# A change to a kernel

A Trainium2 kernel in raw Bass. Each change is traced through the code before it is run; then its result is given, and at the end why.

## The inputs

From the reference program:

~~~python
kernel_name = 'mk_lm_tower_d1_tok_ids256_r4_29c906'
~~~

The reference program's inputs, by name, type and shape:

~~~text
x: int32 [8, 512]
L0_tok_token_emb: float32 [8000, 64]
L0_tok_instr_emb: float32 [1024, 64]
L0_tok_arg_emb: float32 [1024, 64]
L0_tok_gamma: float32 [64]
L0_tok_beta: float32 [64]
L0_attn_Wcq: float32 [64, 96]
L0_attn_q_norm_w: float32 [96]
L0_attn_Wq_nope: float32 [96, 512]
L0_attn_Wq_rope: float32 [96, 1024]
L0_attn_Wckv: float32 [64, 32]
L0_attn_kv_norm_w: float32 [32]
L0_attn_Wk_nope: float32 [32, 512]
L0_attn_Wv: float32 [32, 512]
L0_attn_Wk_rope: float32 [64, 64]
L0_attn_W_imp: float32 [64, 1]
L0_attn_Wsel_k: float32 [64, 1536]
L0_attn_Wsel_v: float32 [64, 512]
L0_attn_Wwin_k: float32 [64, 1536]
L0_attn_Wwin_v: float32 [64, 512]
L0_attn_Wgate: float32 [64, 3]
L0_attn_Wproj: float32 [512, 64]
L0_ffn_router_w: float32 [8, 64]
L0_ffn_w1: float32 [8, 64, 64]
L0_ffn_b1: float32 [8, 64]
L0_ffn_w2: float32 [8, 64, 64]
L0_ffn_b2: float32 [8, 64]
~~~

## The kernel

This version passes the check below. Parts that the changes do not touch are left out, as marked.

~~~python
import concourse.bass as bass
from concourse import mybir
from contextlib import ExitStack
B, T, C = 8, 512, 64
P = 128
NT = T // P
TILES = B * NT
NH, NOPE, ROPE, VD = 16, 32, 64, 32
HD = NOPE + ROPE
CQ, CKV = 96, 32
KEEP = 128
QW = NOPE + ROPE + NOPE
LAT = CQ + CKV + ROPE
LATP = LAT + NOPE
NE = 8
# ... lines 16 to 24 stand in the diff
        "L0_attn_Wsel_k", "L0_attn_Wsel_v", "L0_attn_Wwin_k", "L0_attn_Wwin_v", "L0_attn_Wgate",
        "L0_attn_Wproj", "L0_ffn_router_w", "L0_ffn_w1", "L0_ffn_b1", "L0_ffn_w2", "L0_ffn_b2"]
def tower(nc, d, out):
    fp32, bf16, fp16, i32 = mybir.dt.float32, mybir.dt.bfloat16, mybir.dt.float16, mybir.dt.int32
    ALU, ACT, AX = mybir.AluOpType, mybir.ActivationFunctionType, mybir.AxisListType
    ds = bass.ds
    ctx = ExitStack()
    with ctx:
        def sb(name, shape, dt=fp32):
            return ctx.enter_context(nc.sbuf_tensor(name, shape, dt))
# ... lines 35 to 38 left out
        cst = sb("cst", [P, K_END])
        ident = cst[:, K_ID:K_ID + P]
# ... lines 41 to 47 stand in the diff
        gamma_b = sb("gamma_b", [P, C])
# ... lines 49 to 65 left out
        rwT = sb("rwT", [P, NE])
# ... lines 67 to 77 stand in the diff
        lat_all = sb("lat_all", [P, TILES, LATP])
# ... lines 79 to 85 stand in the diff
        st = sb("st", [P, 6, 2 * TILES])
        vall = sb("vall", [P, 9, NH * VD])
        oT = sb("oT", [P, 4, T])
# ... lines 89 to 97 left out
        lat_b = sb("lat_b", [P, NT, LATP])
        xn_b = sb("xn_b", [P, NT, C])
        xnT_b = sb("xnT_b", [P, T])
# ... lines 101 to 120 left out
        ksT = [sb(f"ksT{i}", [P, KEEP]) for i in range(2)]
# ... lines 122 to 129 left out
        osum = sb("osum", [P, NT, VD])
# ... lines 131 to 138 stand in the diff
        O = ps("O", [P, 512])
        X = ps("X", [P, 512])
        s = {n: sem(n) for n in [
# ... lines 142 to 149 left out
            "scores_ready", "max_ready", "probs_ready", "pT_psum", "pT_hi", "pT_sb", "pv_done", "comb_done",
# ... lines 151 to 157 stand in the diff
            def __init__(self, eng, name):
                self.eng, self.sem, self.n = eng, s[name], 0
            def link(self, ins):
                ins.then_inc(self.sem, 1)
                self.n += 1
                self.eng.wait_ge(self.sem, self.n)
        VBANK = [S[0][:, 0:512], S[0][:, 512:1024], S[1][:, 0:512], S[1][:, 512:1024]]
        ZT = PT[:, 7 * P:8 * P]
        TBANK = [X[0:C, :], S[0][0:C, 0:512]]
        LEAD = ["cq", "k1", "qp0", "qp1", "sel", "kp0", "kp1", "qT0", "kT0", "sT0", "qT1"]
# ... lines 168 to 172 left out
        def xbase(b):
            return b * NX + len(LEAD)
# ... lines 175 to 177 left out
        def _(sp):
            def ld(dst, src, name):
                sp.dma_start(dst, src).then_inc(s[name], 16)
# ... lines 181 to 204 left out
            ld(rwT[0:C], d["c_rwT"], w)
            for c in range(4):
# ... lines 207 to 217 stand in the diff
                sp.dma_start(lat_b[:], lat_all[:, ds(b * NT, NT), :]).then_inc(s["ld_lat"], 16)
                sp.dma_start(xn_b[:], xn_all[:, ds(b * NT * C, NT * C)].rearrange("p (t c) -> p t c", t=NT)).then_inc(s["ld_lat"], 16)
            def load_ranks(b):
                sp.dma_start(rank_b[:], rankT[:, ds(b, 1), :].rearrange("p a t -> p (a t)")).then_inc(s["ld_rank"], 16)
# ... lines 222 to 225 left out
            sp.wait_ge(s["phaseA"], 1)
            load_ranks(0)
            with sp.Fori(0, B - 1) as b:
                sp.wait_ge(s["x_ready"], xbase(b) + x_lead("sel") + 1)
                load_latents(b + 1)
# ... lines 231 to 236 stand in the diff
                sp.dma_start(out_v[ds(b, 1)].rearrange("a p t c -> (a p) t c"),
                             h_all[:, ds(b * NT * C, NT * C)].rearrange("p (t c) -> p t c", t=NT)).then_inc(s["stored"], 16)
            sp.wait_ge(s["stored"], 16 * B)
        @block.gpsimd
        def _(g):
            ch = Chain(g, "pool_chain")
            g.memset(ones[:], 1.0).then_inc(s["kconst"], 1)
            g.memset(wknBD[:], 0.0).then_inc(s["kconst"], 1)
            g.memset(wimp[:], 0.0).then_inc(s["kconst"], 1)
            for i in range(2):
                g.memset(kk[i][:, :, 0:NOPE], 0.0).then_inc(s["kconst"], 1)
            g.memset(lat_all[:, :, LAT:LATP], 0.0).then_inc(s["kconst"], 1)
            for i in range(2):
# ... lines 250 to 255 stand in the diff
                for t in range(NT):
# ... lines 257 to 263 left out
            hf, hb = ROPE // 2, B // 2
# ... lines 265 to 300 left out
                g.tensor_tensor(o_b[:, :, ds(hh * VD, VD)], osum[:], obr[par][:, :, 2, :], ALU.add).then_inc(s["osum_done"], 1)
# ... lines 302 to 313 left out
            rope_k(0, 0, 0, xbase(0) + x_lead("kp0"))
# ... lines 315 to 326 stand in the diff
                split_values(1, b, NH - 1)
# ... lines 328 to 330 left out
                rope_q(1, b + 1, 1, xbase(b + 1) + x_lead("qp1"))
# ... lines 332 to 341 stand in the diff
                return nc.scalar.activation(dst, src, ACT.Copy)
            act.sem_inc(s["x_evac"], 1)
            act.sem_inc(s["probs_ready"], 2)
# ... lines 345 to 382 left out
            def probs(u, t, b, U):
                n1, n2, n3 = kblocks(t)
                par = u % 2
                act.wait_ge(s["max_ready"], U + 1)
                act.wait_ge(s["pT_psum"], U + 1)
                for k, (lo, n) in enumerate(((0, n1), (4 * P, n2), (5 * P, n3))):
# ... lines 389 to 395 stand in the diff
                act.wait_ge(s["pv_done"], U + 1)
                for lo, n in ((0, n1), (4 * P, P + n3)):
# ... lines 398 to 405 stand in the diff
                        evac(kwT[1 - p][:], X[:, 0:T], xb + x_index(0, "kT"))
# ... lines 407 to 410 left out
                    if t == 3 and last < 1:
                        evac(qT[p][:], X[:, 0:T], xb + x_index(0, "qT"))
# ... lines 413 to 425 stand in the diff
            def lead(kinds, i, nxt):
# ... lines 427 to 441 left out
                def attended(c):
                    act.wait_ge(s["oT_psum"], (b - 1) * 4 + c + 1)
                    copy(oT[:, c, :], PT[:, 0:512]).then_inc(s["oT_act"], 1)
# ... lines 445 to 459 left out
            for i in range(7):
                lead(LEAD, i, 0)
# ... lines 462 to 471 stand in the diff
            with act.Fori(0, B - 1) as b:
                heads(b)
# ... lines 474 to 516 stand in the diff
            ch = Chain(dve, "dve_chain")
            L = ch.link
            dve.sem_inc(s["comb_done"], 1)
            dve.sem_inc(s["pT_sb"], 1)
            dve.sem_inc(s["ffn_hs"], 4)
# ... lines 522 to 588 left out
            def bc(ap, shape):
                return ap.to_broadcast(shape)
# ... lines 591 to 598 left out
            def layernorm(dst, src, k, n0=0, n1=TILES):
                n = n1 - n0
                s3, d3, q3 = (x[:, n0 * C:n1 * C].rearrange("p (n c) -> p n c", c=C) for x in (src, dst, scr))
                m = st[:, 4, 0:n]
                L(v.tensor_reduce(m, s3, op=ALU.add, axis=AX.X))
                L(v.tensor_scalar(m, m, 1.0 / C, None, ALU.mult))
                L(v.tensor_tensor(d3, s3, bc(m.unsqueeze(2), [P, n, C]), ALU.subtract))
                L(v.tensor_tensor(q3, d3, d3, ALU.mult))
                L(v.tensor_reduce(st[:, 0, 0:n], q3, op=ALU.add, axis=AX.X))
                ins = v.tensor_scalar(st[:, 0, 0:n], st[:, 0, 0:n], 1.0 / C, 1e-5, ALU.mult, ALU.add)
                ins.then_inc(s["var_ready"], 1)
                rsqrt(n, k)
                return v.tensor_tensor(d3, d3, bc(st[:, 2, 0:n].unsqueeze(2), [P, n, C]), ALU.mult)
# ... lines 612 to 625 left out
                v.tensor_scalar(st[:, 0, TILES:], st[:, 5, TILES:], 1.0 / CKV, 1e-6, ALU.mult, ALU.add).then_inc(s["var_ready"], 1)
# ... lines 627 to 705 left out
                                ALU.mult).then_inc(s["comb_done"], 1)
# ... lines 707 to 713 stand in the diff
                    if nxt is not None and last == 1 and t == 1:
# ... lines 715 to 719 left out
                    if last < 2 or t < 1:
# ... lines 721 to 726 stand in the diff
                        value(b + 1, (t - 2) * 2 + 1)
# ... lines 728 to 732 left out
            def attended(b, c):
                dve.wait_ge(s["oT_psum"], b * 4 + c + 1)
                v.tensor_copy(oT[:, c, :], PT[:, 512:1024]).then_inc(s["oT_dve"], 1)
# ... lines 736 to 738 left out
                v.tensor_tensor(hb, O[:, 0:NT * C], hb, ALU.add).then_inc(s["h_done"], 1)
# ... lines 740 to 756 left out
            split_selected(0, xbase(0) + x_lead("sel"))
# ... lines 758 to 766 stand in the diff
                mark_selected(b + 1)
                nxt = xbase(b + 1) - len(LEAD)
# ... lines 769 to 827 stand in the diff
                    dve.wait_ge(s["ffn_gelu"], b * 4 + c + 1)
# ... lines 829 to 843 stand in the diff
            pe.sem_inc(s["pv_done"], 2)
            pe.sem_inc(s["pT_psum"], 2)
# ... lines 846 to 866 left out
            def transposes(name, sb_name, b_lo=0, b_hi=B, behind_evac=None):
                for b in range(b_lo, b_hi):
                    if b >= 2:
                        pe.wait_ge(s[sb_name], b - 1)
                    for t in range(NT):
                        n_ = (b * NT + t) * C
                        last = tp(TBANK[b % 2][:, t * P:(t + 1) * P], xn_all[:, n_:n_ + C], ident)
                    last.then_inc(s[name], 1)
                    if behind_evac is not None and b >= 1:
                        pe.wait_ge(s[sb_name], b)
                        behind_evac(b - 1)
# ... lines 878 to 963 left out
            def scores(u, t, par, U):
                pe.wait_ge(s["probs_ready"], U + 1)
                z = S[u % 2]
                n1, n2, n3 = kblocks(t)
                q = qT[par][:, t * P:(t + 1) * P]
# ... lines 969 to 979 stand in the diff
                    last = tp(PT[:, lo:lo + P], src[:, lo:lo + P], ident)
                last.then_inc(s["pT_psum"], 1)
            def values(u, t, p, U, first):
                pe.wait_ge(s["pT_sb"], U + 2)
# ... lines 984 to 987 left out
                for k, (blocks, v0) in enumerate((([0, 1, 2, 3][:t + 1], 0), ([4], 8),
# ... lines 989 to 991 left out
                    for j, (i, c, a) in enumerate(parts):
                        last = mm(o, w[:, c, blocks[i] * P:(blocks[i] + 1) * P],
# ... lines 994 to 1000 stand in the diff
# ... lines 1001 to 1011 left out
                    if last < 2 or t < 1:
                        if t == 1:
                            pe.wait_ge(s["x_evac"], xb + x_index(0, "kT") + 2)
# ... lines 1015 to 1021 stand in the diff
                    values(u, t, p, U + t, H)
# ... lines 1023 to 1035 left out
                def attended(c):
                    if c >= 2:
                        pe.wait_ge(s[["oT_act", "oT_dve"][c % 2]], (b - 1) * 2 + 1)
                    for t in range(NT):
                        last = tp(PT[:, (c % 2) * 512 + t * P:(c % 2) * 512 + (t + 1) * P], o_b[:, t, c * P:(c + 1) * P], ident)
                    last.then_inc(s["oT_psum"], 1)
# ... lines 1042 to 1068 left out
            def project(b, H):
                pe.wait_ge(s["comb_done"], H + 1)
                pe.wait_ge(s["oT_act"], b * 2 + 2)
                pe.wait_ge(s["oT_dve"], b * 2 + 2)
                for t in range(NT):
# ... lines 1074 to 1083 stand in the diff
            pe.wait_ge(s["rank_ready"], 1)
# ... lines 1085 to 1094 left out
            with pe.Fori(0, B - 1) as b:
                heads(b)
                nxt = xbase(b + 1) - len(LEAD)
                for p in range(2):
# ... lines 1099 to 1148 stand in the diff
                    if c == 3:
                        last.then_inc(s["ffn_y"], 1)
                    if more:
                        weights(b + 1, c)
            def back(b, first=False):
                pe.wait_ge(s["ffn_yT"], b + 1)
                if not first:
                    pe.wait_ge(s["ffn_out1"], b)
                pe.nop(nofuse=True)
# ... lines 1158 to 1187 stand in the diff
    c[:, K_ID:K_ID + P] = np.eye(P)
# ... lines 1189 to 1193 left out
    for col, tab in ((K_COS, np.cos(ang)), (K_SIN, np.sin(ang))):
        for t in range(5):
# ... lines 1196 to 1202 stand in the diff
        pair[e, e // 2, e % 2] = 1.0
# ... lines 1204 to 1222 left out
~~~

## The check

Each version is built for the chip and then run in the instruction-level simulator with its race detector on. The run must end, and the outputs must be finite and agree with the reference within bounds. A version can fail by a data race, a semaphore race, a deadlock, NaN or inf, wrong values, a read of memory that it has not written, or a refusal by the build. The simulator fills memory that was never written with NaN and refuses most reads of bytes that still belong to an earlier tile. The race detector takes semaphore waits and drains, with what follows from them, as order. Queue order serves between TensorE's matmuls and transposes, except in the row-tile case below; on another engine it does not order a compute instruction's write after an earlier compute instruction's read, whatever the distance. It also counts as data races, when nothing orders them, two engines on one PSUM bank and 32-partition quadrant, reads included; two matmuls from different row tiles of one tiling mode into one bank and quadrant; and two Pool instructions in which different Q7 cores both read or both write the same 16 partitions, the cores being counted from each operand's start partition. A wait on an engine's compute instruction covers its earlier compute instructions. Most reads of SBUF or PSUM bytes last written under another tensor's name are refused, padding included.

## Change 1, to the kernel above

~~~diff
--- before.py
+++ after.py
@@ -16,9 +16,8 @@
 NEXT_ID = 5
 NEG = -3.0e38
 PARTS = [(0, 4), (4, 6), (6, B)]
-PARTS_FFN = [(0, 5), (5, B)]
 PSCALE = 2.0 ** 15
-K_ID, K_MASK, K_COS, K_SIN, K_IOTA, K_TRI, K_END = 0, 128, 384, 704, 1024, 1152, 1216
+K_ID, K_MASK, K_COS, K_SIN, K_IOTA, K_DESC, K_END = 0, 128, 384, 704, 1024, 1152, 1164
 ARGS = ["x", "L0_tok_token_emb", "L0_tok_instr_emb", "L0_tok_arg_emb", "L0_tok_gamma", "L0_tok_beta",
         "L0_attn_Wcq", "L0_attn_q_norm_w", "L0_attn_Wq_nope", "L0_attn_Wq_rope", "L0_attn_Wckv",
         "L0_attn_kv_norm_w", "L0_attn_Wk_nope", "L0_attn_Wv", "L0_attn_Wk_rope", "L0_attn_W_imp",
@@ -41,7 +40,8 @@
         cos5 = cst[:, K_COS:K_COS + 5 * ROPE].rearrange("p (t r) -> p t r", t=5)
         sin5 = cst[:, K_SIN:K_SIN + 5 * ROPE].rearrange("p (t r) -> p t r", t=5)
         iota_row = cst[:, K_IOTA:K_IOTA + P]
-        tri = cst[:, K_TRI:K_TRI + NE * NE].rearrange("p (a b) -> p a b", a=NE)
+        desc = cst[:, K_DESC:K_DESC + NE]
+        mhalf = cst[:, K_DESC + NE:K_DESC + NE + NT]
         mask_w = cst[:, K_MASK:K_MASK + 2 * P]
         mask_c = sb("mask_c", [P, T])
         ones = sb("ones", [P, P])
@@ -67,11 +67,14 @@
         w1 = sb("w1", [P, 2, 2, C])
         w2 = sb("w2", [P, NE // 2, C])
         b1 = sb("b1", [P, NE // 2])
-        b2 = sb("b2", [3 * NE, C])
-        b2_rest = sb("b2_rest", [3 * NE, C])
-        b2_parts = sb("b2_parts", [3 * NE, 3, P], bf16)
-        pairsel_in = sb("pairsel_in", [3 * NE, NE // 2, P])
-        pairsel = sb("pairsel", [3 * NE, NE // 2, P], bf16)
+        b2 = sb("b2", [P, C])
+        b2_rest = sb("b2_rest", [P, C])
+        b2_parts = sb("b2_parts", [P, 3, P], bf16)
+        pairsel_in = sb("pairsel_in", [P, NE // 2, P])
+        pairsel = sb("pairsel", [P, NE // 2, P], bf16)
+        bst = sb("bst", [P, NT, 6])
+        lnmv = sb("lnmv", [P, NT, 2])
+        lnr = sb("lnr", [P, NT])
         h_all = sb("h_all", [P, TILES * C])
         xn_all = sb("xn_all", [P, TILES * C])
         xnT_all = sb("xnT_all", [P, B * T])
@@ -79,7 +82,11 @@
         gl_all = sb("gl_all", [P, TILES, 3])
         gate_all = sb("gate_all", [P, B, 3])
         rankT = sb("rankT", [P, B, NT])
-        cT_all = lat_all[0:3 * NE].rearrange("p n c -> p (n c)")[:, 0:B * T // 2].bitcast(bf16)
+        lat_f = lat_all[:].rearrange("p n c -> p (n c)")
+        cT_all = lat_f[:, 0:3 * T // 2].bitcast(bf16)
+        cparts = lat_f[:, 1024:1024 + 3 * T].rearrange("p (g t k) -> p g t k", g=3, t=NT)
+        cpart_b = lat_f[:, 2560:2560 + TILES * NE // 2].bitcast(bf16).rearrange("p (n e) -> p n e", e=NE)
+        route = [lat_f[:, 3072 + i * TILES * NE:3072 + (i + 1) * TILES * NE].rearrange("p (n e) -> p n e", e=NE) for i in range(6)]
         big = sb("big", [P, 3, TILES * C])
         cur = big[:, 0, :]
         scr = big[:, 1:3, :].rearrange("p a n -> p (a n)")
@@ -131,8 +138,7 @@
         hT = [vall[:, i, :] for i in range(4)]
         hs = [vall[:, 4 + i, :] for i in range(4)]
         yT = vall[0:C, 8, :]
-        cparts = lat_b[:].rearrange("p t c -> p (t c)")[:, 0:TILES * 3 * NE].rearrange("p (n a e) -> p n a e", n=TILES, a=3)
-        cpart_b = lat_all[:].rearrange("p n c -> p (n c)")[:, B * T // 2:B * T // 2 + TILES * NE // 2].bitcast(bf16).rearrange("p (n e) -> p n e", e=NE)
+        logits = lat_f[:, 2816:2816 + TILES * NE]
         y1 = [o_b[:, i, 0:NT * C] for i in range(2)]
         S = [ps(f"S{i}", [P, 1024]) for i in range(2)]
         PT = ps("PT", [P, 1024])
@@ -151,7 +157,8 @@
             "coef_chain", "osum_part", "osum_done",
             "x_ready", "x_evac", "rope_tmp", "rope_q", "rope_k",
             "oT_psum", "oT_act", "oT_dve", "attn_psum", "h_done",
-            "t2_psum", "t2_sb", "rl_psum", "rexp_in", "rexp_out", "comb_ready", "pairsel_ready", "cT_psum", "cT_sb",
+            "ld_ffn", "ln_chain", "ln_stats", "ln_pool", "xn_row", "t2_psum", "t2_sb", "t2_up", "xn_kept", "rl_psum", "rl_sb",
+            "rexp_in", "rexp_out", "comb", "part_chain", "comb_ready", "pairsel_ready", "cT_psum", "cT_sb",
             "ffn_h", "ffn_gelu", "ffn_cb", "ffn_hs", "ffn_y", "ffn_yT", "ffn_back", "ffn_out1", "ffn_out", "stored"]}
         block = ctx.enter_context(nc.Block())
         class Chain:
@@ -207,11 +214,14 @@
                 ld(w1[(c % 2) * C:(c % 2) * C + C, c // 2], d["L0_ffn_w1"][2 * c:2 * c + 2].rearrange("e i o -> i e o"), w)
             ld(w2[:], d["L0_ffn_w2"].rearrange("(c e) i o -> (e i) c o", e=2), w)
             ld(b1[:], d["c_b1T"], w)
-            for i in range(3):
-                ld(b2[i * NE:(i + 1) * NE, :], d["L0_ffn_b2"], w)
-                ld(pairsel_in[i * NE:(i + 1) * NE], d["c_pair"].rearrange("e (c m) -> e c m", c=NE // 2), w)
             sp.wait_ge(s["kconst"], 3)
             ld(wimp[0:C, B - 1:B], d["L0_attn_W_imp"], "ld_wimp")
+            sp.wait_ge(s["kconst"], 8)
+            for g_ in range(4):
+                for i in range(3):
+                    r = 32 * g_ + i * NE
+                    ld(b2[r:r + NE, :], d["L0_ffn_b2"], "ld_ffn")
+                    ld(pairsel_in[r:r + NE], d["c_pair"].rearrange("e (c m) -> e c m", c=NE // 2), "ld_ffn")
             sp.wait_ge(s["lat_done"], 2)
             sp.wait_ge(s["xnT_sb"], B)
             def load_latents(b):
@@ -231,6 +241,12 @@
                 load_ranks(b + 1)
                 sp.wait_ge(s["x_ready"], xbase(b) + x_index(NH - 3, "kp") + 1)
                 load_rows(b + 1)
+            for b in range(B - 1):
+                sp.wait_ge(s["xn_row"], b + 2)
+                sp.dma_start(xn_all[:, b * NT * C:(b + 1) * NT * C].rearrange("p (t c) -> p t c", t=NT), xn_b[:]).then_inc(s["xn_kept"], 16)
+                sp.wait_ge(s["rl_psum"], b + 1)
+                for half in range(2):
+                    sp.dma_start(xnT_all[half * C:half * C + C, b * T:(b + 1) * T], xnT_b[0:C]).then_inc(s["t2_up"], 16)
             out_v = out.rearrange("b (t p) c -> b p t c", p=P)
             with sp.Fori(0, B) as b:
                 sp.wait_ge(s["ffn_out"], b + 1)
@@ -250,6 +266,11 @@
                 g.memset(vh[i][:, 0, :, VD:VD + 1], 1.0).then_inc(s["ones_col"], 1)
                 g.memset(vh[i][:, 1, :, VD:VD + 1], 0.0).then_inc(s["ones_col"], 1)
             g.sem_inc(s["osum_done"], 2)
+            g.memset(b2[:], 0.0).then_inc(s["kconst"], 1)
+            g.memset(pairsel_in[:], 0.0).then_inc(s["kconst"], 1)
+            g.sem_inc(s["xn_row"], 1)
+            g.sem_inc(s["xn_kept"], 16)
+            g.sem_inc(s["t2_up"], 32)
             g.wait_ge(s["idx_ready"], 1)
             tables = [d["L0_tok_token_emb"], d["L0_tok_instr_emb"], d["L0_tok_arg_emb"]]
             for b in range(B):
@@ -315,12 +336,48 @@
             rope_q(1, 0, 1, xbase(0) + x_lead("qp1"))
             rope_k(1, 0, 1, xbase(0) + x_lead("kp1"))
             split_first(0)
-            def heads(b):
+            def normalise(i, x3):
+                g.wait_ge(s["ln_stats"], i + 1)
+                g.wait_ge(s["xn_kept"], i * 16 + 16)
+                g.nop(nofuse=True)
+                h3 = h_all[:, ds(i * (NT * C), NT * C)].rearrange("p (t c) -> p t c", t=NT)
+                g.tensor_scalar(lnr[:], lnmv[:, :, 1], 1e-5, None, ALU.add).then_inc(s["ln_pool"], 1)
+                g.tensor_tensor(x3, h3, lnmv[:, :, 0:1].to_broadcast([P, NT, C]), ALU.subtract).then_inc(s["ln_pool"], 1)
+                g.wait_ge(s["ln_pool"], i * 3 + 2)
+                g.tensor_tensor(lnr[:], lnr[:], mhalf, ALU.pow).then_inc(s["ln_pool"], 1)
+                g.wait_ge(s["ln_pool"], i * 3 + 3)
+                g.tensor_tensor(x3, x3, lnr[:].unsqueeze(2).to_broadcast([P, NT, C]), ALU.mult).then_inc(s["xn_row"], 1)
+            def weight_parts(b_lo, b_hi, k):
+                n = slice(b_lo * NT, b_hi * NT)
+                c, w = route[0][:, n], route[5][:, n]
+                cb = cpart_b[:, n]
+                def place(i):
+                    for gr in range(3):
+                        lo, hi = max(b_lo, (0, 4, 7)[gr]), min(b_hi, (4, 7, 8)[gr])
+                        if lo < hi:
+                            for t in range(NT):
+                                j = 32 * (lo - (0, 4, 7)[gr]) + i * NE
+                                o = cparts[:, gr, t, 32 * (lo - (0, 4, 7)[gr]):32 * (hi - (0, 4, 7)[gr])]
+                                last = g.tensor_copy(o.rearrange("p (b k) -> p b k", k=32)[:, :, i * NE:(i + 1) * NE],
+                                                     w.rearrange("p (b t) e -> p b t e", t=NT)[:, lo - b_lo:hi - b_lo, t, :])
+                    return last
+                g.wait_ge(s["comb"], k)
+                for i in range(3):
+                    ch.link(g.tensor_copy(cb, c))
+                    ch.link(g.tensor_copy(w, cb))
+                    last = place(i)
+                    if i < 2:
+                        last = g.tensor_tensor(c, c, w, ALU.subtract)
+                        ch.link(last)
+                last.then_inc(s["comb_ready"], 1)
+            def heads(b, rows=False):
                 with g.Fori(0, NH // 2 - 1) as hp:
                     for par in range(2):
                         split_values(1 - par, b, hp * 2 + (par + 1))
                         rope_q(par, b, hp * 2 + (par + 2), xbase(b) + hp * 8 + x_index(par, "qp"))
                         rope_k(par, b, hp * 2 + (par + 2), xbase(b) + hp * 8 + x_index(par, "kp"))
+                        if rows and par == 0:
+                            normalise(hp, xn_b[:])
                         branch_sum(par, b, hp * 2 + par)
             with g.Fori(0, B - 1) as b:
                 heads(b)
@@ -332,10 +389,22 @@
                 branch_sum(1, b, NH - 1)
                 rope_k(1, b + 1, 1, xbase(b + 1) + x_lead("kp1"))
                 split_first(b + 1)
-            heads(B - 1)
+            g.wait_ge(s["ld_ffn"], 16 * 24)
+            ch.link(g.memset(b2_parts[:], 0.0))
+            ch.link(g.tensor_copy(b2_parts[:, 0, 0:C], b2[:]))
+            ch.link(g.tensor_tensor(b2_rest[:], b2[:], b2_parts[:, 0, 0:C], ALU.subtract))
+            ch.link(g.tensor_copy(b2_parts[:, 1, 0:C], b2_rest[:]))
+            g.tensor_tensor(b2_parts[:, 2, 0:C], b2_rest[:], b2_parts[:, 1, 0:C], ALU.subtract)
+            g.memset(lat_f[:, 1024:1024 + 3 * T], 0.0)
+            ch.link(g.tensor_copy(pairsel[:], pairsel_in[:]))
+            g.sem_inc(s["pairsel_ready"], 1)
+            heads(B - 1, True)
             split_values(1, B - 1, NH - 1)
             branch_sum(0, B - 1, NH - 2)
+            weight_parts(0, B - 1, 1)
             branch_sum(1, B - 1, NH - 1)
+            normalise(B - 1, xn_all[:, (B - 1) * NT * C:].rearrange("p (t c) -> p t c", t=NT))
+            weight_parts(B - 1, B, 2)
         @block.scalar
         def _(act):
             def copy(dst, src):
@@ -389,7 +458,7 @@
                     last = nc.scalar.activation(pr[par][:, lo:lo + n], S[par][:, lo:lo + n], ACT.Exp,
                                                 bias=negm[par][:, k:k + 1], scale=-1.0)
                 last.then_inc(s["probs_ready"], 1)
-            def take_hi(u, t, U, keys=None):
+            def take_hi(u, t, U, keys=None, rows=None):
                 par = u % 2
                 n1, n2, n3 = kblocks(t)
                 act.wait_ge(s["pT_psum"], U + 3)
@@ -398,8 +467,16 @@
                     last = nc.scalar.activation(pT[par][:, 0, lo:lo + n], PT[:, lo:lo + n], ACT.Copy, scale=PSCALE)
                     if lo > 0 and keys is not None:
                         last = copy(keys, ZT)
+                    if rows is not None and t == 1 and lo == 0:
+                        act.wait_ge(s["t2_up"], rows * 32 + 32)
+                        last = copy(xnT_b[0:C, 0:2 * P], PT[0:C, 2 * P:4 * P])
+                    if rows is not None and t == 2:
+                        i = 2 if lo == 0 else 3
+                        last = copy(xnT_b[0:C, i * P:(i + 1) * P], PT[0:C, 3 * P:4 * P] if lo == 0 else ZT[0:C])
+                    if rows is not None and t == 0 and lo == 0:
+                        last = copy(logits[:, ds(rows * (NT * NE), NT * NE)], PT[:, P:P + NT * NE])
                     last.then_inc(s["pT_hi"], 1)
-            def turn(b, U, xb, p, last, nxt=None):
+            def turn(b, U, xb, p, last, nxt=None, rows=None):
                 for t in range(NT):
                     u = p * NT + t
                     if t == 0 and last < 2:
@@ -413,13 +490,19 @@
                     if nxt is not None and last in (1, 2):
                         lead(LEAD[:7], (t - 1 if last == 1 else t + 3), nxt)
                     if last < 2 or t < 3:
-                        take_hi(u + 1, (t + 1) % NT, U + t + 1, ksT[1 - p][:] if t == 0 and last < 2 else None)
+                        take_hi(u + 1, (t + 1) % NT, U + t + 1, ksT[1 - p][:] if t == 0 and last < 2 else None, rows)
                     if nxt is not None and last == 2 and t >= 2:
                         if t == 2:
                             act.wait_ge(s["v_split"], b * NH + NH)
                         value(b + 1, (t - 2) * 2)
                     if last < 2 or t < 1:
                         probs(u + 3, (t + 3) % NT, b, U + t + 3)
+                    if last == 1 and nxt is None and t == 1:
+                        route_exp(0, B - 1, 1)
+            def route_exp(b_lo, b_hi, k):
+                act.wait_ge(s["rexp_in"], k)
+                e = route[0][:, b_lo * NT:b_hi * NT]
+                nc.scalar.activation(e, e, ACT.Exp).then_inc(s["rexp_out"], 1)
             def value(b, i):
                 act.wait_ge(s["v_psum"], b * 9 + i + 1)
                 copy(vall[:, i, :], VBANK[i % 4]).then_inc(s["v_act"], 1)
@@ -462,10 +545,11 @@
             value(0, 0)
             value(0, 2)
             behind(0, 0, 0, True)
-            def heads(b):
+            def heads(b, rows=False):
                 with act.Fori(0, NH // 2 - 1) as hp:
                     for p in range(2):
-                        turn(b, b * (NH * NT) + hp * 8 + p * NT, xbase(b) + hp * 8 + p * 4, p, 0)
+                        turn(b, b * (NH * NT) + hp * 8 + p * NT, xbase(b) + hp * 8 + p * 4, p, 0,
+                             rows=hp if rows and p == 1 else None)
             def last_heads(b, nxt):
                 for p in range(2):
                     turn(b, b * (NH * NT) + (NH - 2 + p) * NT, xbase(b) + (NH - 2 + p) * 4, p, 1 + p, nxt)
@@ -474,43 +558,42 @@
                 nxt = xbase(b + 1) - len(LEAD)
                 last_heads(b, nxt)
                 behind(b + 1, nxt, (b + 1) * (NH * NT), False)
-            heads(B - 1)
+            heads(B - 1, True)
             last_heads(B - 1, None)
-            for c in range(0, 4, 2):
-                act.wait_ge(s["oT_psum"], (B - 1) * 4 + c + 1)
-                copy(oT[:, c, :], PT[:, 0:512]).then_inc(s["oT_act"], 1)
-            for b in range(B):
-                for i, (b_lo, b_hi) in enumerate(PARTS_FFN):
-                    if b == (0, 2)[i]:
-                        act.wait_ge(s["var_ready"], 2 * len(PARTS) + 2 + i)
-                        n = (b_hi - b_lo) * NT
-                        nc.scalar.activation(st[:, 1, 0:n], st[:, 0, 0:n], ACT.Sqrt).then_inc(s["std_ready"], 1)
-                act.wait_ge(s["t2_psum"], b + 1)
-                copy(xnT_all[0:C, b * T:(b + 1) * T], TBANK[b % 2])
-                copy(xnT_all[C:P, b * T:(b + 1) * T], TBANK[b % 2]).then_inc(s["t2_sb"], 1)
-            act.wait_ge(s["rexp_in"], 1)
-            nc.scalar.activation(scr[:, 0:TILES * NE], scr[:, 0:TILES * NE], ACT.Exp).then_inc(s["rexp_out"], 1)
-            for b in range(B):
-                act.wait_ge(s["cT_psum"], b + 1)
-                copy(cT_all[:, b * T:(b + 1) * T], PT[0:3 * NE, (b % 2) * 512:(b % 2) * 512 + 512]).then_inc(s["cT_sb"], 1)
             def gelus(b):
                 for c in range(4):
                     act.wait_ge(s["ffn_h"], b * 4 + c + 1)
                     act.wait_ge(s["ffn_hs"], b * 4 + c + 1)
                     nc.scalar.activation(hT[c], S[c // 2][:, (c % 2) * 512:(c % 2) * 512 + 512], ACT.Gelu,
                                          bias=b1[:, c:c + 1]).then_inc(s["ffn_gelu"], 1)
-            def take_y(b, first):
+            def take_y(b):
                 act.wait_ge(s["ffn_y"], b + 1)
-                if not first:
+                if b > 0:
                     act.wait_ge(s["ffn_back"], b)
                 copy(yT, O[0:C, :]).then_inc(s["ffn_yT"], 1)
+            def take_weights(k, rows):
+                act.wait_ge(s["cT_psum"], k + 1)
+                copy(cT_all[0:rows, k * T:(k + 1) * T], X[0:rows, :]).then_inc(s["cT_sb"], 1)
+            def last_rows():
+                act.wait_ge(s["t2_psum"], 1)
+                copy(xnT_all[0:C, (B - 1) * T:], X[0:C, :])
+                copy(xnT_all[C:P, (B - 1) * T:], X[0:C, :]).then_inc(s["t2_sb"], 1)
             gelus(0)
-            gelus(1)
-            take_y(0, True)
-            with act.Fori(0, B - 2) as b:
-                gelus(b + 2)
-                take_y(b + 1, False)
-            take_y(B - 1, False)
+            for c in range(0, 4, 2):
+                act.wait_ge(s["oT_psum"], (B - 1) * 4 + c + 1)
+                copy(oT[:, c, :], PT[:, 0:512]).then_inc(s["oT_act"], 1)
+            take_weights(0, P)
+            take_weights(1, P)
+            for b in range(B):
+                if b < B - 1:
+                    gelus(b + 1)
+                take_y(b)
+                if b == 0:
+                    last_rows()
+                if b == 2:
+                    route_exp(B - 1, B, 2)
+                if b == 5:
+                    take_weights(2, 32)
         @block.vector
         def _(dve):
             v = nc.vector
@@ -707,7 +790,53 @@
             def value(b, i):
                 dve.wait_ge(s["v_psum"], b * 9 + i + 1)
                 v.tensor_copy(vall[:, i, :], VBANK[i % 4]).then_inc(s["v_dve"], 1)
-            def turn(b, H, p, last, nxt=None):
+            def row_stats(i):
+                dve.wait_ge(s["xn_row"], i + 1)
+                for t in range(NT):
+                    last = v.bn_stats(bst[:, t, :], h_all[:, ds(i * (NT * C) + t * C, C)])
+                last.then_inc(s["ln_chain"], 1)
+                dve.wait_ge(s["ln_chain"], i + 1)
+                dve.nop(nofuse=True)
+                for t in range(NT):
+                    last = v.bn_aggr(lnmv[:, t, :], bst[:, t, :])
+                last.then_inc(s["ln_stats"], 1)
+            def choose(b_lo, b_hi, step, k):
+                n0, n1 = b_lo * NT, b_hi * NT
+                n = n1 - n0
+                e, w, oh1, e2, oh2 = (route[i][:, n0:n1] for i in range(5))
+                m, r, m2, f = (st[:, i, 0:n] for i in range(4))
+                def wide(x):
+                    return bc(x.unsqueeze(2), [P, n, NE])
+                def first_of(oh, x, top):
+                    L(v.tensor_tensor(w, x, wide(top), ALU.is_equal))
+                    L(v.tensor_tensor(w, w, bc(desc.unsqueeze(1), [P, n, NE]), ALU.mult))
+                    L(v.tensor_reduce(f, w, op=ALU.max, axis=AX.X))
+                    L(v.tensor_tensor(oh, w, wide(f), ALU.is_equal))
+                if step == 0:
+                    lg = logits[:, n0 * NE:n1 * NE].rearrange("p (n e) -> p n e", e=NE)
+                    L(v.tensor_reduce(m, lg, op=ALU.max, axis=AX.X))
+                    v.tensor_tensor(e, lg, wide(m), ALU.subtract).then_inc(s["rexp_in"], 1)
+                if step == 1:
+                    dve.wait_ge(s["rexp_out"], k)
+                    L(v.tensor_reduce(m, e, op=ALU.add, axis=AX.X))
+                    L(v.reciprocal(r, m))
+                    L(v.tensor_tensor(e, e, wide(r), ALU.mult))
+                    L(v.tensor_reduce(m, e, op=ALU.max, axis=AX.X))
+                if step == 2:
+                    first_of(oh1, e, m)
+                if step == 3:
+                    L(v.scalar_tensor_tensor(e2, oh1, -2.0, e, ALU.mult, ALU.add))
+                    L(v.tensor_reduce(m2, e2, op=ALU.max, axis=AX.X))
+                if step == 4:
+                    first_of(oh2, e2, m2)
+                if step == 5:
+                    v.tensor_tensor(m, m, m2, ALU.add)
+                    L(v.tensor_tensor(oh1, oh1, oh2, ALU.add))
+                    v.tensor_scalar(m, m, 1e-12, None, ALU.max)
+                    L(v.tensor_tensor(e, e, oh1, ALU.mult))
+                    L(v.reciprocal(r, m))
+                    v.tensor_tensor(e, e, wide(r), ALU.mult).then_inc(s["comb"], 1)
+            def turn(b, H, p, last, nxt=None, rows=None):
                 U = H * NT
                 for t in range(NT):
                     u = p * NT + t
@@ -721,6 +850,12 @@
                         maxima(u + 3, (t + 3) % NT, U + t + 3)
                     if last < 2 or t < 3:
                         take_lo(u + 1, (t + 1) % NT, U + t + 1)
+                    if rows is not None and t == 1:
+                        row_stats(rows)
+                    if nxt is None and last == 1:
+                        choose(0, B - 1, t, 1)
+                    if nxt is None and last == 2 and t < 2:
+                        choose(0, B - 1, t + 4, 1)
                     if nxt is not None and last == 2 and t >= 2:
                         if t == 2:
                             dve.wait_ge(s["v_split"], H + 1)
@@ -758,9 +893,9 @@
             value(0, 1)
             value(0, 3)
             behind(0, 0, True)
-            def heads(b):
+            def heads(b, rows=False):
                 with dve.Fori(0, NH // 2 - 1) as hp:
-                    turn(b, b * NH + hp * 2, 0, 0)
+                    turn(b, b * NH + hp * 2, 0, 0, rows=hp if rows else None)
                     turn(b, b * NH + hp * 2 + 1, 1, 0)
             with dve.Fori(0, B - 1) as b:
                 heads(b)
@@ -769,59 +904,14 @@
                 turn(b, b * NH + (NH - 2), 0, 1, nxt)
                 turn(b, b * NH + (NH - 1), 1, 2, nxt)
                 behind(b + 1, (b + 1) * (NH * NT), False)
-            heads(B - 1)
+            heads(B - 1, True)
             turn(B - 1, B * NH - 2, 0, 1)
             turn(B - 1, B * NH - 1, 1, 2)
             attended(B - 1, 1)
             attended(B - 1, 3)
             residual(B - 1)
             dve.wait_ge(s["h_done"], B)
-            for i, (b_lo, b_hi) in enumerate(PARTS_FFN):
-                layernorm(xn_all, h_all, 2 * len(PARTS) + 2 + i, b_lo * NT, b_hi * NT).then_inc(s["xn_ready"], 1)
-            n = TILES * NE
-            e3 = scr[:, 0:n].rearrange("p (n e) -> p n e", e=NE)
-            c3 = scr[:, n:2 * n].rearrange("p (n e) -> p n e", e=NE)
-            big4 = big[:, 0, :].rearrange("p (n a e) -> p n a e", n=TILES, a=NE)
-            eq4 = big[:, 2, :].rearrange("p (n a e) -> p n a e", n=TILES, a=NE)
-            m = st[:, 4, 0:TILES]
-            r3 = st[:, 5, 0:TILES]
-            dve.wait_ge(s["rl_psum"], B)
-            l3 = PT[:, 0:n].rearrange("p (n e) -> p n e", e=NE)
-            L(v.tensor_reduce(m, l3, op=ALU.max, axis=AX.X))
-            v.tensor_tensor(e3, l3, bc(m.unsqueeze(2), [P, TILES, NE]), ALU.subtract).then_inc(s["rexp_in"], 1)
-            dve.wait_ge(s["rexp_out"], 1)
-            L(v.tensor_reduce(m, e3, op=ALU.add, axis=AX.X))
-            L(v.reciprocal(r3, m))
-            L(v.tensor_tensor(e3, e3, bc(r3.unsqueeze(2), [P, TILES, NE]), ALU.mult))
-            for a_ in range(NE):
-                mine = bc(e3[:, :, a_:a_ + 1], [P, TILES, NE])
-                v.tensor_tensor(big4[:, :, a_, :], e3, mine, ALU.is_gt)
-                last = v.tensor_tensor(eq4[:, :, a_, :], e3, mine, ALU.is_equal)
-            L(last)
-            for a_ in range(NE):
-                last = v.tensor_tensor(eq4[:, :, a_, :], eq4[:, :, a_, :], bc(tri[:, a_:a_ + 1, :], [P, TILES, NE]), ALU.mult)
-            L(last)
-            L(v.tensor_tensor(big[:, 0, :], big[:, 0, :], big[:, 2, :], ALU.add))
-            L(v.tensor_reduce(c3, big4, op=ALU.add, axis=AX.X))
-            L(v.tensor_scalar(c3, c3, 2.0, None, ALU.is_lt))
-            L(v.tensor_tensor(c3, c3, e3, ALU.mult))
-            L(v.tensor_reduce(m, c3, op=ALU.add, axis=AX.X))
-            L(v.tensor_scalar(m, m, 1e-12, None, ALU.max))
-            L(v.reciprocal(r3, m))
-            L(v.tensor_tensor(c3, c3, bc(r3.unsqueeze(2), [P, TILES, NE]), ALU.mult))
-            for i in range(2):
-                L(v.tensor_copy(cpart_b, c3))
-                L(v.tensor_copy(cparts[:, :, i, :], cpart_b))
-                last = v.tensor_tensor(c3 if i == 0 else cparts[:, :, 2, :], c3, cparts[:, :, i, :], ALU.subtract)
-                if i == 0:
-                    L(last)
-            last.then_inc(s["comb_ready"], 1)
-            L(v.memset(b2_parts[:], 0.0))
-            L(v.tensor_copy(b2_parts[:, 0, 0:C], b2[:]))
-            L(v.tensor_tensor(b2_rest[:], b2[:], b2_parts[:, 0, 0:C], ALU.subtract))
-            L(v.tensor_copy(b2_parts[:, 1, 0:C], b2_rest[:]))
-            v.tensor_tensor(b2_parts[:, 2, 0:C], b2_rest[:], b2_parts[:, 1, 0:C], ALU.subtract)
-            v.tensor_copy(pairsel[:], pairsel_in[:]).then_inc(s["pairsel_ready"], 1)
+            row_stats(B - 1)
             def expert_scale(b):
                 for c in range(4):
                     dve.wait_ge(s["ffn_cb"], b * 4 + c + 1)
@@ -829,15 +919,27 @@
                     v.tensor_tensor(hs[c], hT[c], PT[:, (c % 2) * 512:(c % 2) * 512 + 512], ALU.mult).then_inc(s["ffn_hs"], 1)
             def finish(b, y):
                 dve.wait_ge(s["ffn_back"], b + 1)
-                v.tensor_tensor(y, X[:, 0:NT * C], xn_all[:, ds(b * (NT * C), NT * C)], ALU.add).then_inc(s["ffn_out1"], 1)
+                v.tensor_tensor(y, X[:, 0:NT * C], xn_all[:, b * (NT * C):(b + 1) * (NT * C)], ALU.add).then_inc(s["ffn_out1"], 1)
                 dve.wait_ge(s["ffn_out1"], b + 1)
-                hb = h_all[:, ds(b * (NT * C), NT * C)]
+                hb = h_all[:, b * (NT * C):(b + 1) * (NT * C)]
                 v.tensor_tensor(hb, y, hb, ALU.add).then_inc(s["ffn_out"], 1)
             expert_scale(0)
-            with dve.Fori(0, B - 1) as b:
-                expert_scale(b + 1)
-                finish(b, y1[0])
-            finish(B - 1, y1[1])
+            for b in range(B):
+                if b < B - 1:
+                    expert_scale(b + 1)
+                if b == 0:
+                    dve.wait_ge(s["rl_psum"], B)
+                    L(v.tensor_copy(logits[:, (B - 1) * NT * NE:], X[:, 0:NT * NE]))
+                    dve.sem_inc(s["rl_sb"], 1)
+                if b == 1:
+                    choose(B - 1, B, 0, 2)
+                if b == 3:
+                    for i in range(1, 4):
+                        choose(B - 1, B, i, 2)
+                if b == 4:
+                    choose(B - 1, B, 4, 2)
+                    choose(B - 1, B, 5, 2)
+                finish(b, y1[b % 2])
         @block.tensor
         def _(pe):
             mm, tp = nc.tensor.matmul, nc.tensor.transpose
@@ -969,11 +1071,27 @@
                 mm(z[:, 0:n1], q, k1T[:, 0:n1], start=True, stop=True)
                 mm(z[:, 4 * P:5 * P], q, ksT[par][:], start=True, stop=True)
                 mm(z[:, 5 * P:5 * P + n3], q, kwT[par][:, (t + 1) * P - n3:(t + 1) * P], start=True, stop=True).then_inc(s["scores_ready"], 1)
-            def turn_probs(u, t, U, keys=None):
+            def turn_rows(i, block):
+                return tp(PT[0:C, block * P:(block + 1) * P], xn_b[:, i, :], ident)
+            def turn_probs(u, t, U, keys=None, rows=None):
                 pe.wait_ge(s["probs_ready"], U + 3)
                 pe.wait_ge(s["pT_sb"], U + 1)
                 n1, n2, n3 = kblocks(t)
                 src = pr[u % 2]
+                if rows is not None and t == 1:
+                    pe.wait_ge(s["xn_row"], rows + 2)
+                    pe.nop(nofuse=True)
+                    turn_rows(0, 2)
+                    turn_rows(1, 3)
+                if rows is not None and t in (0, 2):
+                    pe.nop(nofuse=True)
+                if rows is not None and t == 2:
+                    turn_rows(2, 3)
+                    turn_rows(3, 7)
+                if rows is not None and t == 0:
+                    for i in range(NT):
+                        last = mm(PT[:, P + i * NE:P + (i + 1) * NE], xnT_b[:, i * P:(i + 1) * P], rwT[:], start=True, stop=True)
+                    last.then_inc(s["rl_psum"], 1)
                 if keys is not None:
                     tp(ZT, kk[keys][:, 4, :], ident)
                 for lo in list(range(0, n1, P)) + list(range(4 * P, 5 * P + n3, P)):
@@ -994,7 +1112,7 @@
                                   vh[p][:, a, v0 + i, :],
                                   start=(j == 0), stop=(j == len(parts) - 1))
                 last.then_inc(s["pv_done"], 1)
-            def turn(h, H, xb, p, last, b=None, nxt=None):
+            def turn(h, H, xb, p, last, b=None, nxt=None, rows=None):
                 U = H * NT
                 for t in range(NT):
                     u = p * NT + t
@@ -1015,7 +1133,9 @@
                             pe.wait_ge(s["pT_hi"], 2 * U + 4)
                         scores(u + 3, (t + 3) % NT, p if t < 1 else 1 - p, U + t + 3)
                     if last < 2 or t < 3:
-                        turn_probs(u + 1, (t + 1) % NT, U + t + 1, 1 - p if t == 0 and last < 2 else None)
+                        turn_probs(u + 1, (t + 1) % NT, U + t + 1, 1 - p if t == 0 and last < 2 else None, rows)
+                    if nxt is None and last == 2 and t in (1, 2):
+                        hidden(0, (2 * t - 2, 2 * t - 1))
                     if nxt is not None and last == 2 and t >= 2:
                         value(b, (t - 2) * 2)
                         value(b, (t - 2) * 2 + 1)
@@ -1074,10 +1194,23 @@
                     for c in range(4):
                         last = mm(O[:, t * C:(t + 1) * C], oT[:, c, t * P:(t + 1) * P], wproj[:, c, :], start=(c == 0), stop=(c == 3))
                 last.then_inc(s["attn_psum"], 1)
-            def heads(b):
+            def heads(b, rows=False):
                 with pe.Fori(0, NH // 2 - 1) as hp:
                     for p in range(2):
-                        turn(hp * 2 + p, b * NH + hp * 2 + p, xbase(b) + hp * 8 + p * 4, p, 0)
+                        turn(hp * 2 + p, b * NH + hp * 2 + p, xbase(b) + hp * 8 + p * 4, p, 0,
+                             rows=hp if rows and p == 1 else None)
+            def hidden(b, chunks=(0, 1, 2, 3), between=None):
+                if 0 in chunks and b < B - 1:
+                    pe.wait_ge(s["t2_up"], 32 * (b + 2))
+                for c in chunks:
+                    if b > 0:
+                        pe.wait_ge(s["ffn_gelu"], b * 4 + (c - 3))
+                    pe.nop(nofuse=True)
+                    half = slice((c % 2) * C, (c % 2) * C + C)
+                    mm(S[c // 2][:, (c % 2) * 512:(c % 2) * 512 + 512], w1[half, c // 2].rearrange("i e o -> i (e o)"),
+                       xnT_all[half, b * T:(b + 1) * T], start=True, stop=True).then_inc(s["ffn_h"], 1)
+                    if c == 1 and between is not None:
+                        between()
             pe.wait_ge(s["wqk_split"], 2)
             for kind in LEAD[:4]:
                 lead(kind, 0, 0)
@@ -1099,50 +1232,46 @@
                     turn(NH - 2 + p, b * NH + (NH - 2 + p), xbase(b) + (NH - 2 + p) * 4, p, 1 + p, b + 1, nxt)
                 behind(b + 1, nxt, (b + 1) * NH, False)
                 pe.wait_ge(s["h_done"], b + 1)
-            heads(B - 1)
+            heads(B - 1, True)
             for p in range(2):
                 turn(NH - 2 + p, B * NH - 2 + p, xbase(B - 1) + (NH - 2 + p) * 4, p, 1 + p)
-            pe.wait_ge(s["osum_done"], B * NH + 2)
-            pe.wait_ge(s["pT_sb"], B * NH * NT + 1)
-            for c in range(4):
+            def part_rows(b):
+                k = (0, 4, 7)[sum(b >= e for e in (4, 7))]
+                return slice(32 * (b - k), 32 * (b - k) + 3 * NE), slice((0, 1, 2)[(0, 4, 7).index(k)] * T, (0, 1, 2)[(0, 4, 7).index(k)] * T + T)
+            def turn_weights(k, rows):
+                for t in range(NT):
+                    last = tp(X[0:rows, t * P:(t + 1) * P], cparts[:, k, t, 0:rows], ident)
+                last.then_inc(s["cT_psum"], 1)
+            def attended(c):
                 if c >= 2:
                     pe.wait_ge(s[["oT_act", "oT_dve"][c % 2]], (B - 1) * 2 + 1)
                 for t in range(NT):
                     last = tp(PT[:, (c % 2) * 512 + t * P:(c % 2) * 512 + (t + 1) * P], o_b[:, t, c * P:(c + 1) * P], ident)
                 last.then_inc(s["oT_psum"], 1)
-            project(B - 1, B * NH)
-            pe.wait_ge(s["h_done"], B)
-            pe.wait_ge(s["x_evac"], xbase(B) - len(LEAD) + 1)
-            def router(b):
-                for n_ in range(b * NT, b * NT + NT):
-                    last = mm(PT[:, n_ * NE:(n_ + 1) * NE], xnT_all[:, n_ * P:(n_ + 1) * P], rwT[:], start=True, stop=True)
+            def last_rows():
+                pe.wait_ge(s["xn_row"], B + 1)
+                for t in range(NT):
+                    last = tp(X[0:C, t * P:(t + 1) * P], xn_all[:, ((B - 1) * NT + t) * C:((B - 1) * NT + t + 1) * C], ident)
+                last.then_inc(s["t2_psum"], 1)
+            def last_router():
+                pe.wait_ge(s["t2_sb"], 1)
+                for t in range(NT):
+                    n_ = (B - 1) * NT + t
+                    last = mm(X[:, t * NE:(t + 1) * NE], xnT_all[:, n_ * P:(n_ + 1) * P], rwT[:], start=True, stop=True)
                 last.then_inc(s["rl_psum"], 1)
-            for i, (b_lo, b_hi) in enumerate(PARTS_FFN):
-                pe.wait_ge(s["xn_ready"], len(PARTS) + 1 + i)
-                transposes("t2_psum", "t2_sb", b_lo, b_hi, router)
-            pe.wait_ge(s["t2_sb"], B)
-            router(B - 1)
-            def hidden(b, waits=True, between=None):
-                for c in range(4):
-                    if waits:
-                        pe.wait_ge(s["ffn_gelu"], b * 4 + (c - 3))
-                        pe.nop(nofuse=True)
-                    half = slice((c % 2) * C, (c % 2) * C + C)
-                    mm(S[c // 2][:, (c % 2) * 512:(c % 2) * 512 + 512], w1[half, c // 2].rearrange("i e o -> i (e o)"),
-                       xnT_all[half, b * T:(b + 1) * T], start=True, stop=True).then_inc(s["ffn_h"], 1)
-                    if c == 1 and between is not None:
-                        between()
             def weights(b, c):
                 pe.wait_ge(s["ffn_hs"], b * 4 + c + 3)
                 pe.nop(nofuse=True)
-                mm(PT[:, (c % 2) * 512:(c % 2) * 512 + 512], pairsel[:, c, :], cT_all[:, ds(b * T, T)],
+                r, n = part_rows(b)
+                mm(PT[:, (c % 2) * 512:(c % 2) * 512 + 512], pairsel[r, c, :], cT_all[r, n],
                    start=True, stop=True).then_inc(s["ffn_cb"], 1)
             def outputs(b, first, more=True):
                 if not first:
                     pe.wait_ge(s["ffn_yT"], b)
                     pe.nop(nofuse=True)
+                r, n = part_rows(b)
                 for i in range(3):
-                    mm(O[:], b2_parts[:, i, :], cT_all[:, ds(b * T, T)], start=(i == 0), stop=(i == 2))
+                    mm(O[:], b2_parts[r, i, :], cT_all[r, n], start=(i == 0), stop=(i == 2))
                 for c in range(4):
                     pe.wait_ge(s["ffn_hs"], b * 4 + c + 5)
                     last = mm(O[0:C, :], w2[:, c, :], hs[c], start=False, stop=True, skip_group_check=True)
@@ -1158,30 +1287,47 @@
                 for t in range(NT):
                     last = tp(X[:, t * C:(t + 1) * C], yT[:, t * P:(t + 1) * P], cst[0:C, 0:C])
                 last.then_inc(s["ffn_back"], 1)
-            hidden(0, False)
+            pe.wait_ge(s["osum_done"], B * NH + 2)
+            pe.wait_ge(s["pT_sb"], B * NH * NT + 1)
+            attended(0)
+            attended(1)
+            pe.wait_ge(s["x_evac"], xbase(B) - len(LEAD) + 1)
             pe.wait_ge(s["comb_ready"], 1)
-            for b in range(B):
-                if b >= 2:
-                    pe.wait_ge(s["cT_sb"], b - 1)
-                for t in range(NT):
-                    last = tp(PT[0:3 * NE, (b % 2) * 512 + t * P:(b % 2) * 512 + (t + 1) * P],
-                              cparts[:, b * NT + t].rearrange("p a e -> p (a e)"), ident)
-                last.then_inc(s["cT_psum"], 1)
-            pe.wait_ge(s["cT_sb"], B)
+            pe.nop(nofuse=True)
+            turn_weights(0, P)
+            attended(2)
+            attended(3)
+            pe.wait_ge(s["cT_sb"], 1)
+            turn_weights(1, P)
+            project(B - 1, B * NH)
+            pe.wait_ge(s["cT_sb"], 2)
             pe.wait_ge(s["pairsel_ready"], 1)
             for c in range(4):
                 weights(0, c)
             hidden(1)
+            pe.wait_ge(s["h_done"], B)
             outputs(0, True)
-            hidden(2, between=lambda: back(0, True))
+            last_rows()
+            def first_back():
+                last_router()
+                pe.wait_ge(s["rl_sb"], 1)
+                back(0, True)
+            hidden(2, between=first_back)
             outputs(1, False)
-            for b in range(B - 3):
-                hidden(b + 3, between=lambda: back(b + 1))
-                outputs(b + 2, False)
+            for b in range(3, B):
+                if b == B - 1:
+                    pe.wait_ge(s["cT_sb"], 3)
+                hidden(b, between=lambda: back(b - 2))
+                outputs(b - 1, False)
+                if b == B - 2:
+                    pe.wait_ge(s["comb_ready"], 2)
+                    pe.wait_ge(s["ffn_out1"], B - 3)
+                    pe.nop(nofuse=True)
+                    turn_weights(2, 32)
             back(B - 2)
             outputs(B - 1, False, False)
             back(B - 1)
-N_W = 33
+N_W = 27
 def _constants():
     import numpy as np
     c = np.zeros((P, K_END), np.float32)
@@ -1196,7 +1342,8 @@
             rows = tab[(t % NT) * P:(t % NT) * P + P]
             c[:, col + t * ROPE:col + (t + 1) * ROPE] = np.concatenate([rows, rows], 1)
     c[:, K_IOTA:K_IOTA + P] = np.arange(P)
-    c[:, K_TRI:K_TRI + NE * NE] = (np.arange(NE)[None, :] < np.arange(NE)[:, None]).astype(np.float32).reshape(-1)
+    c[:, K_DESC:K_DESC + NE] = NE - np.arange(NE)
+    c[:, K_DESC + NE:K_DESC + NE + NT] = -0.5
     pos = np.tile(np.arange(T, dtype=np.float32), (B, 1))
     pair = np.zeros((NE, NE // 2, 2, P // 2), np.float32)
     for e in range(NE):
~~~

### Trace

1. Hunks in order.
- Constants: PARTS_FFN and K_TRI go; K_DESC holds 8+4 columns, so K_END is 1164.
- Buffers: b2, b2_rest, b2_parts and pairsel take 128 partitions; bst, lnmv and lnr are new.
- cT_all, cparts, cpart_b, route[0..5] and logits are now laid out together as views of lat_all.
- Semaphores: ld_ffn, ln_*, xn_row, t2_up, xn_kept, rl_sb, comb and part_chain.
- SP: 24 FFN loads after kconst 8; a loop storing xn_b and xnT_b to xn_all and xnT_all.
- Pool: memsets, normalise, weight_parts, bias splitting.
- Act: row copies in take_hi, route_exp, take_weights, last_rows.
- DVE: row_stats, choose, static finish.
- PE: turn_rows and logits in PT, hidden(0) inside the last head, cT through X, N_W 27.

2. Counts. kconst is raised by ones, wknBD, wimp, two kk, lat_all, b2 and pairsel_in: 8. All come before Pool's `idx_ready` wait. Six loads left `w`, so 33 becomes 27. ld_ffn receives 4·3·2 = 24 loads, matching `16 * 24`. The counts agree.

3. Do the lat_all views overlap? Its row is 32·224 = 7168 words. cT_all takes 0–767, cparts 1024–2559, cpart_b 2560–2687, logits 2816–3071, route 3072–4607. They are disjoint and under one name. Group 1 transposes 128 columns with three batches in it; columns 96–127 come from `g.memset(lat_f[:, 1024:1024 + 3 * T], 0.0)`.

4. The row pipeline, i = 0. row_stats waits xn_row 1 (seeded) and raises ln_stats to 1. normalise waits ln_stats 1 and xn_kept 16 (seeded), and its ln_pool values are 1, 2, 3, matching `i * 3 + 2` and `i * 3 + 3`. xn_row becomes 2; SP waits 2 and stores, making xn_kept 32. For i = 7, xn_kept needs 128 = 16 + 7·16. Could lnr be overwritten while the earlier multiply reads it? The next call's xn_kept wait follows a DMA that waited for that multiply's xn_row. The same chain protects xn_b; row_stats' xn_row wait protects bst and lnmv.

5. The PT blocks. At t=1 the probabilities use 0, 1, 4 and the window blocks from 5; rows go to 2 and 3. At t=2 blocks 0–2 are used; rows go to 3 and 7. At t=0 block 0 is used and logits sit at column 128. The key transpose in block 7 goes with t=1, so it does not meet t=2's row. Act reads these before its `pT_hi` increment, and PE refills PT after `pT_sb`. The take_lo body is left out.

6. t2_up. The seed is 32. Row 0 waits 32; row 1 waits 64, which needs two DMAs issued after rl_psum 1, one head pair earlier. hidden(0) waits 64, hidden(6) waits 256 = 32 + 7·32. The logits matmuls for t=0 start after `pT_sb` covers Act's t=2 copy. They close.

7. Does anything still need the attention rows in xnT_b when Act writes `xnT_b[0:C, ...]` at hp = 0? `load_rows(b + 1)` waits for the kp of head NH-3, the last kp, which hints that kp reads a row buffer. Both load_rows' body and kp's operands are left out, so which buffer, and which partition half, cannot be read. Only rows 0:C are written here, and rows C:P stay intact. The point remains an exposure, not a shown fault. The logits matmul takes all 128 rows; what fills rwT[C:P] and xnT_b[C:P] is likewise left out.

8. choose. logits for batches 0–6 are complete when head 13's last slot is taken, before head 14's t=0. DVE raises rexp_in at t=0; Act does route_exp at the end of its t=1; DVE waits rexp_out after its own t=1 maxima and take_lo, so Act's probs is not held up. first_of picks the lowest index of a tie through `desc`: a product of 8−e, its maximum, then equality. e2 subtracts 2 from the winner. Unlinked steps in step 5 are followed by L on a later instruction, which covers them.

9. weight_parts. Each iteration links cb and w, and the first two also the subtraction; the link after the subtraction also covers the placement reads of w. With (0,7), groups 0 and 1 get 4 and 3 batches; with (7,8), group 2 gets one. All operands are in SBUF and start at partition 0, so each Q7 core keeps its own partitions. The `ALU.pow` on Pool has no PSUM operand; the Trainium skill does not say whether that op exists there.

10. hidden(0) in the last head. At t=1 the unit is u=5 and turn_probs(6) has waited for probs(6), so S[0] has been consumed; chunks 0 and 1 use its two banks. At t=2 the same holds for S[1] after probs(7). Chunks with different K halves go to different banks.

11. Row tiles in PT and O. Batches in one group use partitions 0, 32, 64, 96 with K=24. Consecutive writes to a PT bank are parted by ffn_hs: weights(b,c) waits for chunk c−2's scale. O is parted by ffn_yT. Within outputs the bias matmuls share one tile and w2 uses all 128 rows, another tiling mode.

12. X. turn_weights(0), then cT_sb 1, then turn_weights(1), then cT_sb 2; last_rows, t2_sb, last_router, rl_sb, then back(0). In iteration 6, `ffn_out1` 5 means finish(4) has read X before turn_weights(2); cT_sb 3 is awaited before back(5). Each reuse of bank X is separated by a wait on its reader.

13. Tail deadlock? PE at b=6 waits comb_ready 2. DVE reaches choose step 5 at b=4 after expert_scale(5), whose weights are issued in PE's iteration 5. Act's route_exp(2) at b=2 needs rexp_in from DVE's b=1. take_weights(2) follows take_y(5), whose ffn_y comes from outputs(5) before turn_weights(2). No cycle appears.

14. Does finish read xn_all after SP's DMA? normalise(7) waited for all xn_kept; PE's last_rows waited xn_row 9 before any back; finish waits ffn_back. Ordered.

15. Weighing. The counts, banks and views close on the printed lines. The riskiest new access is Act's write of xnT_b during the last batch's heads: its reuse across rows is closed by `act.wait_ge(s["t2_up"], rows * 32 + 32)`, but the attention-side readers are not printed. Were kp to read those rows, values would go wrong or race. No printed line establishes that, so a pass is forecast with moderate confidence.

Verdict before the run: it passes the check (chance of passing: 60 in 100).

### Result

The version passed the check. It also gave the right result on a Trainium2 chip.

## Why change 1 passed

A near version failed with a data race:

~~~text
PsumBankConflict: PSUM bank conflict (core 0): Activation READ(X) and the earlier PE WRITE(X) both use PSUM bank 7, partitions 0-31, and nothing orders them: the earlier instruction is PE instruction #16982 and engine Activation is only synchronized with PE instructions through #16976.
Prior Instruction I-5644 :  PE Matmult out=[dt.float32@X_set+192:[[512, 128], [1, 64]]] in=[dt.float32@cst_set:[[1164, 64], [1, 64]], dt.float32@vall_set+4480:[[4608, 64], [1, 128]]] start_tensor_calc=True stop_tensor_calc=True is_transpose=True tile_size=(64, 128) tile_position=(0, 0)  update:S[ffn_back]++1
[cut]
~~~

From that version to this one:

~~~diff
--- before.py
+++ after.py
@@ -1316,7 +1316,7 @@
             outputs(1, False)
             for b in range(3, B):
+                if b == B - 1:
+                    pe.wait_ge(s["cT_sb"], 3)
                 hidden(b, between=lambda: back(b - 2))
-                if b == B - 1:
-                    pass
                 outputs(b - 1, False)
                 if b == B - 2:
~~~

Bank X is most easily broken in PE's iteration b = 7. At the end of iteration 6, `turn_weights(2, 32)` writes X. Act reads it with `take_weights(2, 32)` and then raises `cT_sb` to 3. In iteration 7, `hidden(b, between=lambda: back(b - 2))` calls back(5) after chunk 1, which transposes into X again.

No other printed wait covers that read. back(5) needs `ffn_yT` 6, raised by take_y(5), which Act issues before take_weights(2). hidden(7) waits `ffn_gelu` 25 and 26 for its first two chunks, from gelus(6), earlier still. `ffn_out1` 5 only shows that finish(4) has read X. So `pe.wait_ge(s["cT_sb"], 3)` ahead of hidden(7) is the one line that orders the two.

The near version has `pass` after hidden instead, hence no wait. Its message names a PE transpose into `X_set+192` that updates `ffn_back` (the t = 3 transpose of a back call) and an Activation read of X synchronized only through PE #16976, not #16982. That pair is back(5) and take_weights(2): once back(0) has run, take_weights(2) is Act's only read of X, its `cT_psum` wait covers the back calls before turn_weights(2), and back(6) waits for an `ffn_yT` that Act raises after the read.

The same wait also orders weights(7, c), which reads group 2 of `cT_all`; the near version lacks that order too for c = 0 and 1, but no failure there is shown. The rule that two engines on one bank and quadrant need order comes from the check, the message and the Trainium skill's PSUM page.

The trace in hindsight. The forecast was right. Step 12 decided it: it names `cT_sb` 3 before back(5), the very wait the near version lacks. Step 4 claims too much for `xn_b`: the `xn_kept` chain covers SP's store of it, not PE's `turn_rows` reads, which rest on `ln_stats`, raised by row_stats after a take_lo whose body is left out. Steps 5 and 7 rested partly on left-out lines (kblocks, take_lo, load_rows, the kp operands, the fill of `rwT[C:P]`), as 5 and 7 partly said. The pass settles in the simulator the doubts over attention readers of `xnT_b` and unwritten rows, and the build and the right chip result settle that `ALU.pow` on Pool is usable here.

To carry over. When a PSUM bank gains an extra use inside a pipelined loop, check that the next writer waits on a semaphore raised after the new reader; a wait on something that engine issued before the read does not cover it.
